# PSUM bank assignment and waits in the last batch's feed-forward tail, with a reordered residual step on the vector queue

A Trainium2 kernel in raw Bass, reviewed for correctness before it was run.

## The reference

~~~python
import numpy as np
import jax
import jax.numpy as jnp
def _softmax(x, axis=-1):
    return jax.nn.softmax(x, axis=axis)
def _gelu(x):
    return jax.nn.gelu(x, approximate=True)
def _silu(x):
    return jax.nn.silu(x)
def _sigmoid(x):
    return jax.nn.sigmoid(x)
def _layernorm(x, axis=-1, eps=1e-05):
    m = jnp.mean(x, axis=axis, keepdims=True)
    v = jnp.var(x, axis=axis, keepdims=True)
    return (x - m) / jnp.sqrt(v + eps)
def _scatter_add(tgt, idx, src, axis=0):
    return tgt.at[idx].add(src)
def _segment_sum(src, seg, n):
    return jax.ops.segment_sum(src, seg, n)
kernel_name = 'mk_adj_preln_d2_adj_r2_2014ed'
def setup_inputs(seed: int=0):
    np.random.seed(seed)
    _w = jnp.asarray
    def _rec_inputs():
        import jax
        import jax.numpy as jnp
        _gk = jax.random.key(seed)
        x = -0.000929 + 1 * jax.random.normal(jax.random.fold_in(_gk, 1), (8, 1024, 256), jnp.float32)
        _a = jax.random.bernoulli(jax.random.fold_in(_gk, 2), 0.015625, (1024, 1024))
        adj = _a.astype(jnp.int32)
        return (x, adj)
    x, adj = _rec_inputs()
    def _L0_gnn_setup():
        import jax, jax.numpy as jnp
        import numpy as np
        B, K, DIN, DOUT = (32, 64, 256, 256)
        key = jax.random.key(seed)
        k1, k2, k3, k4 = jax.random.split(key, 4)
        x = jax.random.normal(k1, (B, K, DIN), dtype=jnp.float32)
        adj = jax.random.randint(k2, (K, K), 0, 2, dtype=jnp.int32)
        W = jax.random.normal(k3, (DOUT, 2 * DIN), dtype=jnp.float32) * 0.02
        b = jax.random.normal(k4, (DOUT,), dtype=jnp.float32) * 0.02
        return {'x': x, 'adj': adj, 'W': W, 'b': b}
    _L0_gnn_all = _L0_gnn_setup()
    _L0_gnn_in = {k: v for k, v in _L0_gnn_all.items() if k in ('W', 'b')}
    del _L0_gnn_all
    def _L1_gnn_setup():
        import jax, jax.numpy as jnp
        import numpy as np
        LEAKY_ALPHA = 0.01
        NEG_INF = -1000000000.0
        LN_EPS = 1e-05
        def _gat_heads(x, adj, W, a):
            O = W.shape[-1]
            Wh = jnp.einsum('bnf,hfo->bhno', x, W)
            f1 = jnp.einsum('bhno,ho->bhn', Wh, a[:, :O])
            f2 = jnp.einsum('bhno,ho->bhn', Wh, a[:, O:])
            e = f1[:, :, :, None] + f2[:, :, None, :]
            e = jnp.where(e > 0, e, LEAKY_ALPHA * e)
            e = jnp.where(adj[None, None] > 0, e, NEG_INF)
            attn = jax.nn.softmax(e, axis=-1)
            return jnp.einsum('bhnm,bhmo->bhno', attn, Wh)
        key = jax.random.key(seed)
        ks = jax.random.split(key, 10)
        B, N, F_in, F_hid, H, F_out, D_ff = (8, 1024, 256, 256, 4, 256, 256)
        s = 0.05
        return {'enc_inputs': jax.random.normal(ks[0], (B, N, F_in), jnp.float32), 'adj': jax.random.randint(ks[1], (N, N), 0, 2, jnp.int32), 'W_heads': jax.random.normal(ks[2], (H, F_in, F_hid), jnp.float32) * s, 'a_heads': jax.random.normal(ks[3], (H, 2 * F_hid), jnp.float32) * s, 'W_out': jax.random.normal(ks[4], (H * F_hid, F_out), jnp.float32) * s, 'a_out': jax.random.normal(ks[5], (2 * F_out,), jnp.float32) * s, 'w1': jax.random.normal(ks[6], (F_out, D_ff), jnp.float32) * s, 'b1': jnp.zeros((D_ff,), jnp.float32), 'w2': jax.random.normal(ks[7], (D_ff, F_out), jnp.float32) * s, 'b2': jnp.zeros((F_out,), jnp.float32), 'ln_gamma': jnp.ones((F_out,), jnp.float32), 'ln_beta': jnp.zeros((F_out,), jnp.float32)}
    _L1_gnn_all = _L1_gnn_setup()
    _L1_gnn_in = {k: v for k, v in _L1_gnn_all.items() if k in ('W_heads', 'a_heads', 'W_out', 'a_out', 'w1', 'b1', 'w2', 'b2', 'ln_gamma', 'ln_beta')}
    del _L1_gnn_all
    return {'x': x, 'adj': adj, 'L0_gnn_W': _L0_gnn_in['W'], 'L0_gnn_b': _L0_gnn_in['b'], 'L1_gnn_W_heads': _L1_gnn_in['W_heads'], 'L1_gnn_a_heads': _L1_gnn_in['a_heads'], 'L1_gnn_W_out': _L1_gnn_in['W_out'], 'L1_gnn_a_out': _L1_gnn_in['a_out'], 'L1_gnn_w1': _L1_gnn_in['w1'], 'L1_gnn_b1': _L1_gnn_in['b1'], 'L1_gnn_w2': _L1_gnn_in['w2'], 'L1_gnn_b2': _L1_gnn_in['b2'], 'L1_gnn_ln_gamma': _L1_gnn_in['ln_gamma'], 'L1_gnn_ln_beta': _L1_gnn_in['ln_beta']}
def reference(x, adj, L0_gnn_W, L0_gnn_b, L1_gnn_W_heads, L1_gnn_a_heads, L1_gnn_W_out, L1_gnn_a_out, L1_gnn_w1, L1_gnn_b1, L1_gnn_w2, L1_gnn_b2, L1_gnn_ln_gamma, L1_gnn_ln_beta):
    import jax
    import jax.numpy as jnp
    def _L0_gnn_ref(x, adj, W, b):
        import jax, jax.numpy as jnp
        import numpy as np
        B, K, DIN, DOUT = (32, 64, 256, 256)
        Din = x.shape[-1]
        Wi, Wj = (W[:, :Din], W[:, Din:])
        mi = jnp.einsum('bkd,od->bko', x, Wi)
        mj = jnp.einsum('bkd,od->bko', x, Wj)
        a = adj.astype(x.dtype)
        deg = a.sum(axis=1)
        out = deg[None, :, None] * (mi + b) + jnp.einsum('ij,bjo->bio', a, mj)
        return out
    def _L1_gnn_ref(enc_inputs, adj, W_heads, a_heads, W_out, a_out, w1, b1, w2, b2, ln_gamma, ln_beta):
        import jax, jax.numpy as jnp
        import numpy as np
        LEAKY_ALPHA = 0.01
        NEG_INF = -1000000000.0
        LN_EPS = 1e-05
        def _gat_heads(x, adj, W, a):
            O = W.shape[-1]
            Wh = jnp.einsum('bnf,hfo->bhno', x, W)
            f1 = jnp.einsum('bhno,ho->bhn', Wh, a[:, :O])
            f2 = jnp.einsum('bhno,ho->bhn', Wh, a[:, O:])
            e = f1[:, :, :, None] + f2[:, :, None, :]
            e = jnp.where(e > 0, e, LEAKY_ALPHA * e)
            e = jnp.where(adj[None, None] > 0, e, NEG_INF)
            attn = jax.nn.softmax(e, axis=-1)
            return jnp.einsum('bhnm,bhmo->bhno', attn, Wh)
        B, N, _ = enc_inputs.shape
        h = jax.nn.elu(_gat_heads(enc_inputs, adj, W_heads, a_heads))
        h = jnp.transpose(h, (0, 2, 1, 3)).reshape(B, N, -1)
        out = _gat_heads(h, adj, W_out[None], a_out[None])[:, 0]
        out = jax.nn.elu(out)
        ffn = jnp.maximum(out @ w1 + b1, 0.0) @ w2 + b2
        y = ffn + out
        mu = jnp.mean(y, axis=-1, keepdims=True)
        var = jnp.var(y, axis=-1, keepdims=True)
        return (y - mu) / jnp.sqrt(var + LN_EPS) * ln_gamma + ln_beta
    h = jnp.maximum(_layernorm(x, axis=-1), 0.0)
    x = x + _L0_gnn_ref(h, adj, L0_gnn_W, L0_gnn_b)
    h = jnp.maximum(_layernorm(x, axis=-1), 0.0)
    x = x + _L1_gnn_ref(h, adj, L1_gnn_W_heads, L1_gnn_a_heads, L1_gnn_W_out, L1_gnn_a_out, L1_gnn_w1, L1_gnn_b1, L1_gnn_w2, L1_gnn_b2, L1_gnn_ln_gamma, L1_gnn_ln_beta)
    return x
_drawn_inputs = setup_inputs
def setup_inputs(seed=0):
    import zlib
    import numpy as np
    out = dict(_drawn_inputs(seed))
    spreads = {'L1_gnn_b1': (0.0, 0.39),
     'L1_gnn_b2': (0.0, 0.1),
     'L1_gnn_ln_gamma': (1.0, 0.2),
     'L1_gnn_ln_beta': (0.0, 0.382)}
    factors = {'L1_gnn_a_heads': 8.0, 'L1_gnn_a_out': 8.0}
    for name, (base, spread) in spreads.items():
        noise = np.random.default_rng([zlib.crc32(name.encode()), seed]).standard_normal(out[name].shape)
        drawn = base * np.exp(spread * noise) if base else spread * noise
        out[name] = jnp.asarray(drawn.astype(out[name].dtype))
    for name, factor in factors.items():
        out[name] = (out[name] * factor).astype(out[name].dtype)
    return out
~~~

## The kernel before

This version passed the check below.

Parts that the change does not touch are left out, as marked.

~~~python
from contextlib import ExitStack
import concourse.bass as bass
from concourse import mybir
ALU = mybir.AluOpType
ACT = mybir.ActivationFunctionType
F32, F16, BF16, I32 = mybir.dt.float32, mybir.dt.float16, mybir.dt.bfloat16, mybir.dt.int32
AX = mybir.AxisListType.X
P = 128
LN_EPS = 1e-5
ALPHA = 0.01
UNIT = 2.0 ** -7
LIN = ALPHA / UNIT
STEP = (1.0 - ALPHA) / UNIT
RATIO = (1.0 - ALPHA) / ALPHA
MASKED = -(2.0 ** 100)
LN_LOG = 11
W_LOG = 13
LN_SCALE = 2.0 ** LN_LOG
WH_LOG = 15 - 4
VAL_SCALE = 2.0 ** (WH_LOG - LN_LOG - W_LOG)
CAT_LOG = 1
F2_SCALE = 2.0 ** -13
VALO_SCALE = 2.0 ** (6 - WH_LOG - W_LOG)
X_SLOTS = 4
PAIR = 2
def build(nc, x, adj, w0, b0, w_heads, a_heads, w_out, a_out, w1, b1, w2, b2, gamma, beta, out):
    B, N, F = x.shape
    H = w_heads.shape[0]
    T = N // P
    KF = F // P
    HF = H * F
    KH = HF // P
    V = F + 2
    NF = 2 * H
    assert H == 4 and T == 8 and KF == 2 and HF == N
    QUADS = {1: T, 2: T // 4}
    UB = 4 * (QUADS[1] + QUADS[2])
    QB = QUADS[1] + QUADS[2]
    DMA = 16
    with ExitStack() as ctx:
        def sb(name, shape, dt, stack=ctx):
            return stack.enter_context(nc.sbuf_tensor(name, shape, dt))
        def sem(name):
            return ctx.enter_context(nc.semaphore(name))
# ... lines 45 to 71 left out
        psum = [ctx.enter_context(nc.psum_tensor(f"ps{i}", [P, 1024], F32)) for i in range(4)]
# ... lines 73 to 105 left out
        def gpsimd_stages(pool):
            def rsqrt(i, s):
                hold(pool, "pool", mv_done[i], s + 1)
                nc.gpsimd.tensor_scalar(rstd[:, :], mv[:, :, 1], LN_EPS, None, ALU.add).then_inc(eps_done[i], 1)
                pool.wait_ge(eps_done[i], s + 1)
                nc.gpsimd.tensor_tensor(rstd[:, :], rstd[:, :], half_neg[:, :], ALU.pow).then_inc(pow_done[i], 1)
# ... lines 112 to 115 left out
        def scalar_stages(act):
            def h0(s):
                act.wait_ge(yn_done[LN_X], s + 1)
                nc.scalar.activation(hs_hi[:, :], yy[:, :, :].rearrange("p t f -> p (t f)"), ACT.Relu).then_inc(h0hi_done, 1)
            def z_out(s, k):
                act.wait_ge(z_ps, s * 4 + 2 * k + 1)
                nc.scalar.activation(cat16[:, 0, KF + k, :], psum[2 * k][:, :], ACT.Copy, scale=2.0 ** CAT_LOG / LN_SCALE).then_inc(cat_act, 1)
                act.wait_ge(z_ps, s * 4 + 2 * k + 2)
                nc.scalar.activation(cat16[:, 0, k, :], psB[:, :], ACT.Copy, scale=2.0 ** CAT_LOG / LN_SCALE).then_inc(cat_act, 1)
            def h1(s, k):
                act.wait_ge(h1_ps, s * 2 + k + 1)
                nc.scalar.activation(h1_hi[:, k, :], psD[:, :], ACT.Relu).then_inc(h1hi_done, 1)
            return h0, z_out, h1
        def vector_stages(dve):
# ... lines 130 to 159 left out
            def z_out(s, k):
                for i, (to, bank) in enumerate(((KF + k, psum[2 * k]), (k, psB))):
                    dve.wait_ge(cat_act, s * 4 + 2 * k + i + 1)
                    nc.vector.scalar_tensor_tensor(cat16[:, 1, to, :], bank[:, :], 2.0 ** CAT_LOG / LN_SCALE, cat16[:, 0, to, :],
                                                   ALU.mult, ALU.subtract).then_inc(cat_dve, 1)
            def x1(s, i):
                dve.wait_ge(x1_done, s * 3 + 1)
                dve.wait_ge(x1_ps, s * 2 + i + 1)
                to = xx[:, i * half:(i + 1) * half, :]
                nc.vector.scalar_tensor_tensor(to, psum[i][:, :].rearrange("p (t f) -> p t f", f=F), sc0[:, 1:2], to,
                                               ALU.mult, ALU.add).then_inc(x1_done, 1)
            def stats_x1(s, t0):
                hold(dve, "dve", x1_done, s * 3 + (3 if t0 else 2))
                stats_of(LN_X1, lambda t: xx[:, t, :], t0)
# ... lines 174 to 180 left out
        def tensor_stages(pe):
            def product(to, pairs):
                for i, (lhsT, rhs) in enumerate(pairs):
                    last = nc.tensor.matmul(to, lhsT, rhs, start=i == 0, stop=i == len(pairs) - 1)
# ... lines 185 to 193 left out
            def d(s, k):
# ... lines 195 to 198 left out
                last.then_inc(z_ps, 1)
            def x1(s, i, t0, n):
                if i == 0 and t0 == 0:
                    pe.wait_ge(cat_dve, s * 4 + 4)
# ... lines 203 to 215 left out
        with ExitStack() as tmp:
# ... lines 217 to 257 left out
            with nc.Block() as block:
                @block.sync
                def _(sp):
# ... lines 261 to 267 left out
                    sp.dma_start(beta_bc[:, :], beta.partition_broadcast(P)).then_inc(c_in, DMA)
                    sp.dma_start(b1_col[:, :], b1.rearrange("(k p) -> p k", p=P), allow_slow_non_contiguous=True).then_inc(c_in, DMA)
                    sp.dma_start(w1_sb[:, :, :], w1.rearrange("(k p) n -> p k n", p=P)).then_inc(c_in, DMA)
                    sp.dma_start(w2_sb[:, :, :], w2.rearrange("(k p) n -> p k n", p=P)).then_inc(c_in, DMA)
                    sp.wait_ge(c_in, 7 * DMA)
                @block.gpsimd
                def _(pool):
                    rsqrt = gpsimd_stages(pool)
                    nc.gpsimd.memset(ident[:, :], 0.0).then_inc(zero_done, 1)
                    nc.gpsimd.memset(ident16[:, :], 0.0).then_inc(zero_done, 1)
                    nc.gpsimd.memset(half_neg[:, :], -0.5)
# ... lines 279 to 300 left out
                def _(act):
                    h0, z_out, h1 = scalar_stages(act)
                    for it in range(T):
                        act.wait_ge(adj_in[it // 2], DMA)
                        nc.scalar.activation(adj16[:, it, :], adj_i[:, it, :], ACT.Copy, accum_out=deg[:, it:it + 1]).then_inc(adj16_done, 1)
                    for it in range(0, T, 2):
                        if it == 4:
# ... lines 308 to 311 left out
                    act.wait_ge(sc0_done, 1)
                    nc.scalar.activation(w0_hi[:, :, :].rearrange("p k n -> p (k n)"), psC[:, :], ACT.Copy, scale=sc0[:, 0:1]).then_inc(w0hi_done, 1)
                    z_out(0, 0)
                    z_out(0, 1)
# ... lines 316 to 418 left out
                def _(pe):
# ... lines 420 to 435 left out
                    pe.wait_ge(at_dve, T // 2)
                    product(psD[:, 512:1024], [(ones[:, :], sq0[:, k * 2 * F:(k + 1) * 2 * F]) for k in range(KF)]).then_inc(norm0_ps, 1)
                    pe.wait_ge(at_act, T // 2)
                    z(0, 0, 0)
# ... lines 440 to 453 left out
                    product(psD[:, 512:512 + NF], [(ones[:, :], sqa[:, k * NF:(k + 1) * NF]) for k in range(KF)])
                    product(psD[:, 512 + NF:512 + NF + 2], [(ones[:, :], sqa[:, 16 + 2 * k:18 + 2 * k]) for k in range(KH)]).then_inc(norm_ps, 1)
                    h1(0, 0)
                    h1(0, 1)
# ... lines 458 to 486 left out
        x1_dram = nc.dram_tensor("x1_rows", [B, N, F], F32).ap()
# ... lines 488 to 497 left out
        proj_ps, valohi_done = sem("proj_ps"), sem("valohi_done")
        o2t_ps, o2t_act, o2t_dve = sem("o2t_ps"), sem("o2t_act"), sem("o2t_dve")
        ff1_ps, ff1_done, ff2_ps = sem("ff1_ps"), sem("ff1_done"), sem("ff2_ps")
        gain_done = sem("gain_done")
        b2_done, beta_done, ffn_done, fin_done = sem("b2_done"), sem("beta_done"), sem("ffn_done"), sem("fin_done")
        def segment(eng, b, layer, quad, hooks=None):
            g0 = b * QB + (0 if layer == 1 else QUADS[1])
# ... lines 505 to 508 left out
                for u in range(4):
                    quad(g0 + q, q, False, u)
                    for step in hooks.get((q, u), ()):
                        step()
            for q in range(-2, min(lo, nq + 2)):
                static(q)
            if hi > lo:
                with eng.Fori(lo, hi) as l:
                    for u in range(4):
                        quad(g0 + l, l, True, u)
            for q in range(max(lo, hi), nq + 2):
                static(q)
        def batches(eng, body):
            body(0, False, True)
            with eng.Fori(1, B - 1) as b:
                body(b, True, True)
            body(B - 1, True, False)
        wh_bank = [psum[jt % 2] for jt in range(T - 1)] + [psC]
        rows_ahead, rows_behind = {2: 0, 3: 1, 4: 2, 5: 4, 6: 6}, {4: 3, 5: 5, 6: 7}
        def wh_steps(tile, row, hooks, i0=0, i1=2 * T):
            for i in range(i0, i1):
                tile(i)
                if i in rows_ahead:
                    row(rows_ahead[i])
                for step in hooks.get(i, ()):
                    step()
                if i in rows_behind:
                    row(rows_behind[i])
        def live(layer, l, full, d, u=0):
            return full or 0 <= 4 * l + u + d < 4 * QUADS[layer]
        def cols(l, width, size, offset=0):
            return bass.ds(l * width + offset, size)
        block = ctx.enter_context(nc.Block())
        @block.sync
        def _(sp):
            def load(to, src, b, s):
                sp.dma_start(to[:, :, :], tokens(src, b)).then_inc(s, DMA)
# ... lines 546 to 562 left out
        def _(pool):
# ... lines 564 to 567 left out
            def add_b2(p, i):
                pool.wait_ge(o2t_ps, p * 2 + 2)
                nc.gpsimd.tensor_tensor(o2t[i], o2t[i], b2_bc[:, :].unsqueeze(1).to_broadcast([P, T // 2, F]), ALU.add).then_inc(b2_done, 1)
            def add_beta(p):
                pool.wait_ge(x1_back, p * DMA + DMA)
                nc.gpsimd.tensor_tensor(xx[:, :, :], xx[:, :, :], beta_bc[:, :].unsqueeze(1).to_broadcast([P, T, F]), ALU.add).then_inc(beta_done, 1)
            def gain(p, i):
                pool.wait_ge(yn_done[LN_Y], p * 2 + i // 2 + 1)
# ... lines 576 to 582 left out
            def body(b, has_prev, has_next):
                pool.wait_ge(f2c_done, b * (T + 1) + 1)
                for jt in range(T):
                    if jt:
                        pool.wait_ge(bc_ps, b * 2 * T + jt)
                    nc.gpsimd.tensor_tensor(diag[:, 0, :].rearrange("p (h n) -> p h n", h=H), ident16[:, :].unsqueeze(1).to_broadcast([P, H, P]),
                                            f2c[:, 0, jt * H:(jt + 1) * H].unsqueeze(2).to_broadcast([P, H, P]), ALU.mult).then_inc(diag_done, 1)
                    if has_prev and jt in (3, 5):
                        add_b2(b - 1, (jt - 3) // 2)
                if has_prev:
# ... lines 593 to 602 left out
                    hooks[1][(6, 3)] = [lambda: rsqrt(LN_X, b + 1)]
                    hooks[2][(0, 1)] = [lambda: rsqrt(LN_X1, b + 1)]
                for layer in (1, 2):
                    def quad(g, l, full, u, layer=layer):
                        n = g * 4
                        if live(layer, l, full, 2, u):
                            pool.wait_ge(r_done, n + u + 3)
                            nc.gpsimd.tensor_tensor(rr[:, u % PAIR, :], rr[:, u % PAIR, :], xr[:, (u + 2) % X_SLOTS, :],
                                                    ALU.add).then_inc(z_done, 1)
                    segment(pool, b, layer, quad, hooks[layer])
            batches(pool, body)
            add_b2(B - 1, 0)
            add_b2(B - 1, 1)
            add_beta(B - 1)
            rsqrt(LN_Y, B - 1)
        @block.scalar
        def _(act):
            h0, z_out, h1 = scalar_stages(act)
            def o2_out(p):
                act.wait_ge(o2t_ps, p * 2 + 1)
                nc.scalar.activation(o2T[:, 0, :], psD[:, :], ACT.Copy).then_inc(o2t_act, 1)
            def hidden(p, k):
                act.wait_ge(ff1_ps, p * 2 + k + 1)
                nc.scalar.activation(ffT[k], psD[:, :], ACT.Relu, bias=b1_col[:, k:k + 1]).then_inc(ff1_done, 1)
            def body(b, has_prev, has_next):
                def wh(i):
                    if i % 2:
                        act.wait_ge(wh_ps, b * T + i // 2 + 1)
                        nc.scalar.activation(val_hi[:, i // 2, :, 0:F], wh_bank[i // 2][:, :].rearrange("p (h f) -> p h f", h=H),
                                             ACT.Copy, scale=VAL_SCALE).then_inc(whhi_done, 1)
                def row(jt):
                    act.wait_ge(bc_ps, b * 2 * T + jt + 1)
                    nc.scalar.activation(cat[:, :, jt * P:(jt + 1) * P], psC[:, jt % 2 * 512:(jt % 2 + 1) * 512].rearrange("p (h n) -> p h n", h=H),
                                         ACT.Copy, scale=scale(S_ROW)).then_inc(f2_ready, 1)
                wh_steps(wh, row, {1: [lambda: o2_out(b - 1)], 4: [lambda: hidden(b - 1, 0)], 5: [lambda: hidden(b - 1, 1)]} if has_prev else {},
                         0, 8)
                hooks = {1: {(-1, 2): [lambda: wh(9), lambda: wh(11)], (-1, 3): [lambda: wh(13)]}, 2: {}}
                if has_next:
                    hooks[1][(7, 2)] = [lambda: h0(b + 1)]
                    hooks[1][(8, 2)] = [lambda: z_out(b + 1, 0)]
                    hooks[1][(9, 0)] = [lambda: z_out(b + 1, 1)]
                    hooks[2][(1, 1)] = [lambda: h1(b + 1, 0)]
                    hooks[2][(1, 3)] = [lambda: h1(b + 1, 1)]
                for layer in (1, 2):
                    def quad(g, l, full, u, layer=layer):
                        n = g * 4
                        s0 = 0 if layer == 1 else 4 * T
                        def rectify():
                            if live(layer, l, full, 2, u):
# ... lines 652 to 654 left out
                                act.wait_ge(p_done, n + u + 1 + PAIR)
                                nc.scalar.activation(rr[:, m % PAIR, :], xr[:, m, :], ACT.Relu, bias=f1[:, cols(l + dq, 4, 1, m)],
                                                     scale=RATIO).then_inc(r_done, 1)
                        post = layer == 1 and live(layer, l, full, -8)
                        if u == 0 and post:
                            act.wait_ge(ht_ps, b * T + l)
                            act.wait_ge(proj_ps, b * T + l - 1)
                            nc.scalar.activation(ht_hi, psD[:, :], ACT.Copy, scale=scale(S_H)).then_inc(hthi_done, 1)
                        if u == 3 and post:
                            act.wait_ge(bc_ps, b * 2 * T + T + l - 1)
                            nc.scalar.activation(f2o[:, cols(l - 2, P, P)], psD[:, 512:512 + P], ACT.Copy).then_inc(f2_ready, 1)
                        rectify()
                        def copy_hi():
                            if live(layer, l, full, 0, u):
                                act.wait_ge(pt_ps, n + u + 1)
                                act.wait_ge(mm_done, n + u + 1)
                                nc.scalar.activation(pt_hi[:, u % PAIR, :], psum[u % PAIR][:, :], ACT.Copy).then_inc(hi_done, 1)
                        def softmax():
                            if live(layer, l, full, 1, u):
# ... lines 674 to 676 left out
                                act.wait_ge(z_done, n + u + 2 + X_SLOTS)
                                nc.scalar.activation(pr[:, m % PAIR, :], rr[:, m % PAIR, :], ACT.Exp, bias=shift[:, cols(l + dq, 4, 1, s0 + m)],
                                                     scale=UNIT).then_inc(p_done, 1)
                        if not full and l == 0 and u == 0:
                            softmax()
                            if layer == 1:
                                wh(2 * T - 1)
                            copy_hi()
                        else:
                            copy_hi()
                            if u == 1 and post:
                                act.wait_ge(proj_ps, b * T + l)
                                nc.scalar.activation(valo_hi[:, cols(l - 2, V, F)], psD[:, 0:F], ACT.Copy, scale=VALO_SCALE).then_inc(valohi_done, 1)
                            softmax()
                        if u < 2 and live(layer, l, full, -4):
                            act.wait_ge(y_done, n + u * PAIR)
                            if u == 0:
                                act.wait_ge(ht_ps, b * T + l if layer == 1 else b * T + T + 1)
                            nc.scalar.activation(eq[:, u * 2 * F:(u + 1) * 2 * F], yq[:, u * 2 * F:(u + 1) * 2 * F], ACT.Exp).then_inc(exp_done, 1)
                    segment(act, b, layer, quad, hooks[layer])
            act.sem_inc(p_done, PAIR)
            act.wait_ge(ones_done, 1)
            batches(act, body)
            act.wait_ge(out_done, B * DMA)
            o2_out(B - 1)
            hidden(B - 1, 0)
            hidden(B - 1, 1)
        @block.vector
        def _(dve):
            stats_of, means_of, normalise, h0, add_bias, z_out, x1, stats_x1, stats_x, h1 = vector_stages(dve)
            def o2_out(p):
                dve.wait_ge(o2t_ps, p * 2 + 2)
                nc.vector.tensor_copy(o2T[:, 1, :], psD[:, :]).then_inc(o2t_dve, 1)
            def ffn(p, i):
                dve.wait_ge(b2_done, p * 2 + i + 1)
                dve.wait_ge(ff2_ps, p * 2 + i + 1)
                nc.vector.tensor_tensor(o2[i], psD[:, :], o2[i], ALU.add).then_inc(ffn_done, 1)
            def stats_y(p, i):
                hold(dve, "dve", ffn_done, p * 2 + i + 1)
                stats_of(LN_Y, lambda t: o2t[t // half][:, t % half, :], i * half)
            def normalise_y(p, i):
                dve.wait_ge(mv_done[LN_Y], p + 1)
                dve.wait_ge(pow_done[LN_Y], p + 1)
                for t in range(i * half, (i + 1) * half):
                    last = nc.vector.tensor_scalar(yy[:, t, :], o2t[i][:, t % half, :], mv[:, t, 0:1], rstd[:, t:t + 1], ALU.subtract, ALU.mult)
                last.then_inc(yn_done[LN_Y], 1)
            def gain(p, i):
                dve.wait_ge(mv_done[LN_Y], p + 1)
                for t in range(i * half, (i + 1) * half):
                    last = nc.vector.scalar_tensor_tensor(yy[:, t, :], o2t[i][:, t % half, :], mv[:, t, 0:1], gamma_bc[:, :], ALU.subtract, ALU.mult)
                last.then_inc(yn_done[LN_Y], 1)
            def finish(p, i):
                dve.wait_ge(yn_done[LN_Y], p * 2 + i + 1)
                dve.wait_ge(pow_done[LN_Y], p + 1)
                dve.wait_ge(beta_done, p + 1)
                for t in range(i * half, (i + 1) * half):
                    last = nc.vector.scalar_tensor_tensor(yy[:, t, :], yy[:, t, :], rstd[:, t:t + 1], xx[:, t, :], ALU.mult, ALU.add)
                if i:
                    last.then_inc(fin_done, 1)
            def body(b, has_prev, has_next):
# ... lines 737 to 762 left out
                if has_prev:
                    o2_out(b - 1)
                row(3)
                row(4)
# ... lines 767 to 770 left out
                if has_prev:
                    ffn(b - 1, 0)
                hooks = {1: {(-2, 3): [lambda: wh(7)], (-1, 1): [lambda: wh(9)], (-1, 2): [lambda: wh(11), lambda: wh(13), lambda: wh(15)]}, 2: {}}
                if has_prev:
                    p = b - 1
                    hooks[1].update({
                        (-1, 0): [lambda: stats_y(p, 0)],
                        (-1, 2): [lambda: ffn(p, 1), lambda: wh(11), lambda: stats_y(p, 1), lambda: wh(13), lambda: means_of(LN_Y, p), lambda: wh(15)],
                        (0, 3): [lambda: normalise_y(p, 0)], (1, 0): [lambda: normalise_y(p, 1)],
                    })
                if has_next:
                    s = b + 1
                    hooks[1].update({
                        (6, 0): [lambda: stats_x(s, 0)], (6, 3): [lambda: stats_x(s, half), lambda: means_of(LN_X, s)],
                        (7, 0): [lambda: normalise(LN_X, s, 0)], (7, 1): [lambda: normalise(LN_X, s, half)], (7, 3): [lambda: h0(s)],
                        (8, 0): [add_bias], (8, 2): [lambda: z_out(s, 0)], (9, 0): [lambda: z_out(s, 1)],
                    })
                    hooks[2].update({
                        (-1, 2): [lambda: x1(s, 0), lambda: stats_x1(s, 0)], (-1, 3): [lambda: x1(s, 1)],
                        (0, 1): [lambda: stats_x1(s, half), lambda: means_of(LN_X1, s)], (0, 2): [lambda: normalise(LN_X1, s, 0)],
                        (0, 3): [lambda: normalise(LN_X1, s, half)], (1, 2): [lambda: h1(s, 0)], (2, 0): [lambda: h1(s, 1)],
                    })
                for layer in (1, 2):
                    def quad(g, l, full, u, layer=layer):
                        n = g * 4
                        s0 = 0 if layer == 1 else 4 * T
                        def masked_row(u=u):
                            if not live(layer, l, full, 5, u):
                                return
                            m, dq = (u + 5) % 4, (u + 5) // 4
                            if layer == 1 and m == 0:
                                dve.wait_ge(x_done, n + 8)
                                dve.sem_inc(held["dve"], 1)
                                nc.vector.tensor_copy(mask_row[:, :], mask_add[:, cols(l + 2, N, N)]).then_inc(row_done, 1)
                            hold(dve, "dve", bias_done, g + dq + 1)
                            hold(dve, "dve", z_done, n + u + 6)
                            if layer == 1:
                                if m == 0:
                                    if not full and l == -2:
                                        hold(dve, "dve", f2_ready, b * 2 * T + T)
                                    hold(dve, "dve", row_done, b * T + l + 3)
                                row, f2 = mask_row[:, :], cat[:, m, :]
                            else:
                                if m == 0 and l == -2:
                                    hold(dve, "dve", f2_ready, b * 2 * T + 2 * T)
                                tile = 4 * (l + dq) + m
                                row, f2 = mask_add[:, tile * N:(tile + 1) * N], f2o[:, :]
                            nc.vector.tensor_tensor_reduce(out=xr[:, m, :], in0=f2, in1=row, scale=1.0, scalar=MASKED * 2,
                                                           op0=ALU.add, op1=ALU.max, accum_out=mx[:, m:m + 1]).then_inc(x_done, 1)
                        def maxima():
                            f1 = (f1h if layer == 1 else f1o)[:, cols(l + 1, 4, 4)]
                            dve.wait_ge(x_done, n + 9)
                            nc.vector.scalar_tensor_tensor(zt[:, 0, :], mx[:, :], RATIO, f1, ALU.mult, ALU.add).then_inc(zt_done, 1)
                            dve.wait_ge(zt_done, g * 2 + 3)
                            nc.vector.scalar_tensor_tensor(zt[:, 1, :], zt[:, 0, :], 0.0, mx[:, :], ALU.max, ALU.add).then_inc(zt_done, 1)
                            dve.wait_ge(zt_done, g * 2 + 4)
                            nc.vector.tensor_scalar(shift[:, cols(l + 1, 4, 4, s0)], zt[:, 1, :], -UNIT, None, ALU.mult).then_inc(bias_done, 1)
# ... lines 828 to 840 left out
                        if live(layer, l, full, -2, u):
                            k = (u - 2) % 4
                            o = psC[:, (k % PAIR) * 512:(k % PAIR) * 512 + F + 1]
                            dve.wait_ge(mm_done, n + u - 1 + PAIR)
                            nc.vector.reciprocal(rden[:, k:k + 1], o[:, F:F + 1]).then_inc(rden_done, 1)
                            dve.wait_ge(rden_done, n + u - 1)
                            nc.vector.tensor_scalar(yq[:, k * F:(k + 1) * F], o[:, 0:F], rden[:, k:k + 1], scale(S_HINV if layer == 1 else S_OINV),
                                                    ALU.mult, ALU.mult).then_inc(y_done, 1)
                        if u == 2 and live(layer, l, full, 4):
                            maxima()
                        if u in (1, 2) and live(layer, l, full, -4):
                            part = slice((u - 1) * 2 * F, u * 2 * F)
                            dve.wait_ge(exp_done, g * 2 + u - 2)
                            nc.vector.tensor_scalar(eq[:, part], eq[:, part], 1.0, -1.0, ALU.min, ALU.add).then_inc(em1_done, 1)
                            dve.wait_ge(em1_done, g * 2 + u - 2)
                            to = (eq if layer == 1 else o2[l - 1])[:, part]
                            nc.vector.scalar_tensor_tensor(to, yq[:, part], 0.0, eq[:, part], ALU.max, ALU.add).then_inc(elu_done, 1)
                        if u == 1 and post:
                            dve.wait_ge(valohi_done, b * T + l - 1)
                            nc.vector.scalar_tensor_tensor(valo_lo[:, cols(l - 2, V, F)], psD[:, 0:F], VALO_SCALE, valo_hi[:, cols(l - 2, V, F)],
                                                           ALU.mult, ALU.subtract)
                            nc.vector.tensor_scalar(f1o[:, cols(l - 2, 1, 1)], psD[:, F:F + 1], scale(S_FO1), None, ALU.mult)
                            nc.vector.tensor_scalar(f2oc[:, :], psD[:, F + 1:F + 2], scale(S_FO2), None, ALU.mult).then_inc(f2c_done, 1)
                            dve.wait_ge(f2c_done, b * (T + 1) + l)
                            nc.vector.tensor_scalar(diag_o[:, :], ident[:, :], f2oc[:, :], None, ALU.mult).then_inc(diag_done, 1)
                    segment(dve, b, layer, quad, hooks[layer])
            dve.sem_inc(lo_done, PAIR)
            dve.sem_inc(y_done, PAIR)
            dve.sem_inc(bias_done, 1)
            dve.sem_inc(x_done, 1)
            batches(dve, body)
            dve.wait_ge(out_done, B * DMA)
            o2_out(B - 1)
            ffn(B - 1, 0)
            ffn(B - 1, 1)
            stats_y(B - 1, 0)
            stats_y(B - 1, 1)
            means_of(LN_Y, B - 1)
            gain(B - 1, 0)
            gain(B - 1, 1)
            finish(B - 1, 0)
            finish(B - 1, 1)
        @block.tensor
        def _(pe):
            product, z, d, x1, h1 = tensor_stages(pe)
            def o2_T(p, k):
                pe.wait_ge(elu_done, (p * QB + QB) * 2)
                if k == 1:
                    pe.wait_ge(o2t_act, p + 1)
                for t in range(T):
                    last = nc.tensor.transpose(psD[:, t * P:(t + 1) * P], o2t[t // 4][:, t % 4, k * P:(k + 1) * P], ident[:, :])
                last.then_inc(o2t_ps, 1)
            def ff1(p, m):
                pe.wait_ge(o2t_dve, p + 1)
                if m == 1:
                    pe.wait_ge(ff1_done, p * 2 + 1)
                for c in range(2):
                    last = product(psD[:, c * 512:(c + 1) * 512],
                                   [(w1_sb[:, k, m * P:(m + 1) * P], o2T[:, k, c * 512:(c + 1) * 512]) for k in range(KF)])
                last.then_inc(ff1_ps, 1)
            def ff2(p, i):
                pe.wait_ge(ff1_done, p * 2 + 2)
                if i == 1:
                    pe.wait_ge(ffn_done, p * 2 + 1)
                for t in range(T // 2):
                    tok = slice((i * 4 + t) * P, (i * 4 + t + 1) * P)
                    last = product(psD[:, t * F:(t + 1) * F], [(ffT[k][:, tok], w2_sb[:, k, :]) for k in range(KF)])
                last.then_inc(ff2_ps, 1)
            def body(b, has_prev, has_next):
                pe.wait_ge(h1_done, b * 2 + 2)
                three = [(h1_hi, wh_hi), (h1_hi, wh_lo), (h1_lo, wh_hi)]
                for jt in range(T):
                    tok = slice(jt * P, (jt + 1) * P)
                    last = product(psD[:, jt * NF:(jt + 1) * NF], [(h[:, k, tok], w[:, k, HF:HF + NF]) for k in range(KF) for h, w in three])
                last.then_inc(f_ps, 1)
                def wh(i):
                    jt, c = i // 2, i % 2
                    tok = slice(jt * P, (jt + 1) * P)
                    if 2 <= jt < T - 1 and c == 0:
                        pe.wait_ge(wh_done, b * T + jt - 1)
                    if jt == T - 1 and c == 0:
                        pe.wait_ge(f2_ready, b * 2 * T + T)
                    last = product(wh_bank[jt][:, c * 512:(c + 1) * 512],
                                   [(h[:, k, tok], w[:, k, c * 512:(c + 1) * 512]) for k in range(KF) for h, w in three])
                    if c:
                        last.then_inc(wh_ps, 1)
                def row(jt):
# ... lines 928 to 932 left out
                    pe.wait_ge(diaglo_done, b * T + jt + 1)
                    product(psC[:, jt % 2 * 512:(jt % 2 + 1) * 512], [(ones16[:, :], diag[:, part, :]) for part in (0, 1)]).then_inc(bc_ps, 1)
                p = b - 1
                wh_steps(wh, row, {
                    1: [lambda: pe.wait_ge(f2c_done, b * (T + 1) + 1), lambda: o2_T(p, 0)],
                    3: [lambda: o2_T(p, 1)], 4: [lambda: ff1(p, 0)], 5: [lambda: ff1(p, 1)], 6: [lambda: ff2(p, 0)], 9: [lambda: ff2(p, 1)],
                } if has_prev else {})
# ... lines 940 to 953 left out
                for layer in (1, 2):
                    def quad(g, l, full, u, layer=layer):
# ... lines 956 to 964 left out
                        if live(layer, l, full, -1, u):
# ... lines 966 to 972 left out
                            for t in range(T):
                                vh = val_hi[:, t, m, 0:F + 1] if layer == 1 else valo_hi[:, t * V:t * V + F + 1]
                                vl = val_lo[:, t, m, 0:F] if layer == 1 else valo_lo[:, t * V:t * V + F]
                                nc.tensor.matmul(o[:, 0:F + 1], hi[:, t * P:(t + 1) * P], vh, start=t == 0, stop=False)
                                nc.tensor.matmul(o[:, 0:F], hi[:, t * P:(t + 1) * P], vl, start=False, stop=False)
                            pe.wait_ge(lo_done, n + u + PAIR)
                            for t in range(T):
                                vh = val_hi[:, t, m, 0:F + 1] if layer == 1 else valo_hi[:, t * V:t * V + F + 1]
                                last = nc.tensor.matmul(o[:, 0:F + 1], lo[:, t * P:(t + 1) * P], vh, start=False, stop=t == T - 1)
                            last.then_inc(mm_done, 1)
                        if u == 2 and layer == 1 and live(layer, l, full, -8):
                            pe.wait_ge(diag_done, b * 2 * T + T + l - 1)
                            nc.tensor.matmul(psD[:, 512:512 + P], ones[:, :], diag_o[:, :], start=True, stop=True).then_inc(bc_ps, 1)
                        if u == 0 and layer == 1 and live(layer, l, full, -8):
                            pe.wait_ge(ht_done, b * T + l - 1)
                            product(psD[:, 0:V], [(h[:, k * P:(k + 1) * P], w[:, k, :]) for k in range(KH)
                                                  for h, w in ((ht_hi, wo_hi), (ht_hi, wo_lo), (ht_lo, wo_hi))]).then_inc(proj_ps, 1)
                        if u == 3 and layer == 1 and live(layer, l, full, -4):
                            pe.wait_ge(elu_done, g * 2)
                            pe.wait_ge(f2_ready, b * 2 * T + T + l - 1)
                            for k in range(KH):
                                last = nc.tensor.transpose(psD[:, k * P:(k + 1) * P], eq[:, k * P:(k + 1) * P], ident[:, :])
                            last.then_inc(ht_ps, 1)
                    segment(pe, b, layer, quad, hooks[layer])
            pe.sem_inc(mm_done, PAIR)
            pe.sem_inc(ht_ps, 1)
            pe.sem_inc(proj_ps, 1)
            batches(pe, body)
            o2_T(B - 1, 0)
            o2_T(B - 1, 1)
            ff1(B - 1, 0)
            ff1(B - 1, 1)
            ff2(B - 1, 0)
            ff2(B - 1, 1)
_INS = ['x', 'adj', 'L0_gnn_W', 'L0_gnn_b', 'L1_gnn_W_heads', 'L1_gnn_a_heads', 'L1_gnn_W_out', 'L1_gnn_a_out',
        'L1_gnn_w1', 'L1_gnn_b1', 'L1_gnn_w2', 'L1_gnn_b2', 'L1_gnn_ln_gamma', 'L1_gnn_ln_beta']
def kernel(**inputs):
    import numpy as np
    import concourse.bacc as bacc
    from concourse.bass_utils import run_bass_kernel_spmd
    nc = bacc.Bacc("TRN2", target_bir_lowering=False, num_devices=1)
    arrays, args = {}, []
    for name in _INS:
        a = np.ascontiguousarray(inputs[name])
        arrays[f"in_{name}"] = a
        args.append(nc.dram_tensor(f"in_{name}", a.shape, mybir.dt.from_np(a.dtype), kind="ExternalInput").ap())
    out = nc.dram_tensor("out", arrays["in_x"].shape, F32, kind="ExternalOutput").ap()
    build(nc, *args, out)
    r = run_bass_kernel_spmd(nc, [arrays], core_ids=[0])
    return r.results[0]["out"]
~~~

## The change

After the last batch no attention work is left, so the PSUM tensors `psA`, `psB` and `psC` are idle while the feed-forward tail runs entirely through `psD`. The change spreads the tail's two transposes, two hidden products and two output products over all four tensors through `last_banks`. It drops the waits that only kept `psD` from being overwritten, so that PE, ACT and DVE can overlap. DVE also interleaves each half's statistics with its add, and `x1(s, 1)` moves one quad step earlier in layer 2.

~~~diff
--- before.py
+++ after.py
@@ -523,8 +523,9 @@
             with eng.Fori(1, B - 1) as b:
                 body(b, True, True)
             body(B - 1, True, False)
         wh_bank = [psum[jt % 2] for jt in range(T - 1)] + [psC]
+        last_banks = ((psD, psB), (psA, psC))
         rows_ahead, rows_behind = {2: 0, 3: 1, 4: 2, 5: 4, 6: 6}, {4: 3, 5: 5, 6: 7}
         def wh_steps(tile, row, hooks, i0=0, i1=2 * T):
             for i in range(i0, i1):
                 tile(i)
@@ -617,14 +618,14 @@
             rsqrt(LN_Y, B - 1)
         @block.scalar
         def _(act):
             h0, z_out, h1 = scalar_stages(act)
-            def o2_out(p):
+            def o2_out(p, bank=psD):
                 act.wait_ge(o2t_ps, p * 2 + 1)
-                nc.scalar.activation(o2T[:, 0, :], psD[:, :], ACT.Copy).then_inc(o2t_act, 1)
-            def hidden(p, k):
+                nc.scalar.activation(o2T[:, 0, :], bank[:, :], ACT.Copy).then_inc(o2t_act, 1)
+            def hidden(p, k, bank=psD):
                 act.wait_ge(ff1_ps, p * 2 + k + 1)
-                nc.scalar.activation(ffT[k], psD[:, :], ACT.Relu, bias=b1_col[:, k:k + 1]).then_inc(ff1_done, 1)
+                nc.scalar.activation(ffT[k], bank[:, :], ACT.Relu, bias=b1_col[:, k:k + 1]).then_inc(ff1_done, 1)
             def body(b, has_prev, has_next):
                 def wh(i):
                     if i % 2:
                         act.wait_ge(wh_ps, b * T + i // 2 + 1)
@@ -698,20 +699,20 @@
             act.wait_ge(ones_done, 1)
             batches(act, body)
             act.wait_ge(out_done, B * DMA)
             o2_out(B - 1)
-            hidden(B - 1, 0)
-            hidden(B - 1, 1)
+            for i, (bank, bank1) in enumerate(last_banks):
+                hidden(B - 1, i, bank1)
         @block.vector
         def _(dve):
             stats_of, means_of, normalise, h0, add_bias, z_out, x1, stats_x1, stats_x, h1 = vector_stages(dve)
-            def o2_out(p):
+            def o2_out(p, bank=psD):
                 dve.wait_ge(o2t_ps, p * 2 + 2)
-                nc.vector.tensor_copy(o2T[:, 1, :], psD[:, :]).then_inc(o2t_dve, 1)
-            def ffn(p, i):
+                nc.vector.tensor_copy(o2T[:, 1, :], bank[:, :]).then_inc(o2t_dve, 1)
+            def ffn(p, i, bank=psD):
                 dve.wait_ge(b2_done, p * 2 + i + 1)
                 dve.wait_ge(ff2_ps, p * 2 + i + 1)
-                nc.vector.tensor_tensor(o2[i], psD[:, :], o2[i], ALU.add).then_inc(ffn_done, 1)
+                nc.vector.tensor_tensor(o2[i], bank[:, :], o2[i], ALU.add).then_inc(ffn_done, 1)
             def stats_y(p, i):
                 hold(dve, "dve", ffn_done, p * 2 + i + 1)
                 stats_of(LN_Y, lambda t: o2t[t // half][:, t % half, :], i * half)
             def normalise_y(p, i):
@@ -785,9 +786,9 @@
                         (7, 0): [lambda: normalise(LN_X, s, 0)], (7, 1): [lambda: normalise(LN_X, s, half)], (7, 3): [lambda: h0(s)],
                         (8, 0): [add_bias], (8, 2): [lambda: z_out(s, 0)], (9, 0): [lambda: z_out(s, 1)],
                     })
                     hooks[2].update({
-                        (-1, 2): [lambda: x1(s, 0), lambda: stats_x1(s, 0)], (-1, 3): [lambda: x1(s, 1)],
+                        (-1, 2): [lambda: x1(s, 0), lambda: stats_x1(s, 0), lambda: x1(s, 1)],
                         (0, 1): [lambda: stats_x1(s, half), lambda: means_of(LN_X1, s)], (0, 2): [lambda: normalise(LN_X1, s, 0)],
                         (0, 3): [lambda: normalise(LN_X1, s, half)], (1, 2): [lambda: h1(s, 0)], (2, 0): [lambda: h1(s, 1)],
                     })
                 for layer in (1, 2):
@@ -869,43 +870,42 @@
             dve.sem_inc(bias_done, 1)
             dve.sem_inc(x_done, 1)
             batches(dve, body)
             dve.wait_ge(out_done, B * DMA)
-            o2_out(B - 1)
-            ffn(B - 1, 0)
-            ffn(B - 1, 1)
-            stats_y(B - 1, 0)
-            stats_y(B - 1, 1)
+            o2_out(B - 1, last_banks[1][0])
+            for i, (bank, bank1) in enumerate(last_banks):
+                ffn(B - 1, i, bank)
+                stats_y(B - 1, i)
             means_of(LN_Y, B - 1)
             gain(B - 1, 0)
             gain(B - 1, 1)
             finish(B - 1, 0)
             finish(B - 1, 1)
         @block.tensor
         def _(pe):
             product, z, d, x1, h1 = tensor_stages(pe)
-            def o2_T(p, k):
+            def o2_T(p, k, bank=psD):
                 pe.wait_ge(elu_done, (p * QB + QB) * 2)
-                if k == 1:
+                if k == 1 and bank is psD:
                     pe.wait_ge(o2t_act, p + 1)
                 for t in range(T):
-                    last = nc.tensor.transpose(psD[:, t * P:(t + 1) * P], o2t[t // 4][:, t % 4, k * P:(k + 1) * P], ident[:, :])
+                    last = nc.tensor.transpose(bank[:, t * P:(t + 1) * P], o2t[t // 4][:, t % 4, k * P:(k + 1) * P], ident[:, :])
                 last.then_inc(o2t_ps, 1)
-            def ff1(p, m):
+            def ff1(p, m, bank=psD):
                 pe.wait_ge(o2t_dve, p + 1)
-                if m == 1:
+                if m == 1 and bank is psD:
                     pe.wait_ge(ff1_done, p * 2 + 1)
                 for c in range(2):
-                    last = product(psD[:, c * 512:(c + 1) * 512],
+                    last = product(bank[:, c * 512:(c + 1) * 512],
                                    [(w1_sb[:, k, m * P:(m + 1) * P], o2T[:, k, c * 512:(c + 1) * 512]) for k in range(KF)])
                 last.then_inc(ff1_ps, 1)
-            def ff2(p, i):
+            def ff2(p, i, bank=psD):
                 pe.wait_ge(ff1_done, p * 2 + 2)
-                if i == 1:
+                if i == 1 and bank is psD:
                     pe.wait_ge(ffn_done, p * 2 + 1)
                 for t in range(T // 2):
                     tok = slice((i * 4 + t) * P, (i * 4 + t + 1) * P)
-                    last = product(psD[:, t * F:(t + 1) * F], [(ffT[k][:, tok], w2_sb[:, k, :]) for k in range(KF)])
+                    last = product(bank[:, t * F:(t + 1) * F], [(ffT[k][:, tok], w2_sb[:, k, :]) for k in range(KF)])
                 last.then_inc(ff2_ps, 1)
             def body(b, has_prev, has_next):
                 pe.wait_ge(h1_done, b * 2 + 2)
                 three = [(h1_hi, wh_hi), (h1_hi, wh_lo), (h1_lo, wh_hi)]
@@ -997,14 +997,14 @@
             pe.sem_inc(mm_done, PAIR)
             pe.sem_inc(ht_ps, 1)
             pe.sem_inc(proj_ps, 1)
             batches(pe, body)
-            o2_T(B - 1, 0)
-            o2_T(B - 1, 1)
-            ff1(B - 1, 0)
-            ff1(B - 1, 1)
-            ff2(B - 1, 0)
-            ff2(B - 1, 1)
+            for i, (bank, bank1) in enumerate(last_banks):
+                o2_T(B - 1, i, bank)
+            for i, (bank, bank1) in enumerate(last_banks):
+                ff1(B - 1, i, bank1)
+            for i, (bank, bank1) in enumerate(last_banks):
+                ff2(B - 1, i, bank)
 _INS = ['x', 'adj', 'L0_gnn_W', 'L0_gnn_b', 'L1_gnn_W_heads', 'L1_gnn_a_heads', 'L1_gnn_W_out', 'L1_gnn_a_out',
         'L1_gnn_w1', 'L1_gnn_b1', 'L1_gnn_w2', 'L1_gnn_b2', 'L1_gnn_ln_gamma', 'L1_gnn_ln_beta']
 def kernel(**inputs):
     import numpy as np
~~~

## The check

The check is the build for the chip, then a run in the instruction-level simulator with its race detector on. The run must end, and the outputs must be finite and agree with the reference within bounds. The ways it can end:

A. it passes
B. a data race: two accesses to the same memory (SBUF, PSUM or DRAM) that nothing orders, a PSUM bank conflict among them
C. a semaphore race: a wait that different increments can meet, or an increment or clear that is not ordered with a wait and can change what the wait sees
D. deadlock or hang: instructions wait on each other for ever, whether the build finds the cycle, the simulator stops, or the run times out
E. NaN or inf turns up in an output or on the way
F. wrong values: finite, but they differ from the reference by more than the check allows
G. a read of memory that was never written or still holds another tile's data, or an access out of bounds
H. the build refuses the kernel: no space, an operand or instruction that the hardware rules do not allow, or a check of the builder such as low-precision accumulation
I. the chip stops the program with an error

## The review, before the run

**Bank routing.** With `last_banks = ((psD, psB), (psA, psC))`, PE transposes into `psD` and then `psA`. ACT `o2_out` reads `psD` by default, and DVE reads `last_banks[1][0]`, which is `psA`. `ff1` writes `psB` and `psC`, and `hidden` reads the same two. `ff2` writes `psD` and `psA`, and `ffn` reads the same two. Every writer and reader agree, and the shapes are unchanged.

**Are the extra banks free?** `o2_T` still waits for `elu_done >= (p*QB+QB)*2`, with both transposes behind it.
- The last DVE reads of `psC` precede the exps and the final ELU, so that count covers them.
- The `hi` and `lo` copies out of `psum[0]` and `psum[1]` were waited for by PE before the last attention matmuls.

**Reuse inside the tail.**
- `ff2(0)` rewrites `psD`. ACT's read of it precedes `hidden(0)` and `hidden(1)` on ACT's queue, and PE waits for `ff1_done >= p*2+2`.
- `ff2(1)` rewrites `psA`. DVE's read of it is covered by the `o2t_dve` wait in `ff1`.
- `ff1(1)` goes to `psC`, so skipping `ff1_done >= p*2+1` is sound.
- `ff2(1)` goes to `psA`, so skipping `ffn_done` is sound.

**The remaining dropped wait, in `o2_T`.** `if k == 1 and bank is psD: pe.wait_ge(o2t_act, p + 1)` is now skipped for the tail, because k = 1 runs with `psA`. That wait did two jobs. It protected `psD` from the second transpose, and it was the only point shown where PE learned that ACT had finished writing `o2T[:, 0, :]`.

`ff1` reads `o2T[:, k, ...]` for k = 0 and 1, but it waits only on `pe.wait_ge(o2t_dve, p + 1)`. That increment comes from DVE's `tensor_copy` into `o2T[:, 1, :]`.

Looking for another path from ACT's `o2_out(B - 1)` to PE's `ff1(B - 1, 0)`:
- DVE's `o2_out` waits on `out_done` and `o2t_ps >= p*2+2`. Neither comes from ACT's copy.
- Pool's `add_b2` also waits only on `o2t_ps`.
- `elu_done` covers ACT's earlier exps, not this copy.
- `ff1_done` comes later, because `hidden` itself waits for `ff1_ps`.

Nothing orders ACT's write of `o2T[:, 0, :]` before the k = 0 matmuls of `ff1`.

ACT starts one transpose earlier, unless `out_done` holds both engines back and then releases them together. By the Trainium skill's VectorE page, a PSUM source costs about (172+1024)/1.2 ≈ 1.0 µs on ACT and (120+1024)/0.96 ≈ 1.2 µs on DVE. The data will therefore usually be in place and the values may be right, but timing is not an ordering. A race detector should report ACT's write against PE's read of `o2T`. In the batch loop the default `psD` keeps the wait, so only the tail is exposed.

**Semaphore counts.** The increments are unchanged: two each on `o2t_ps`, `ff1_ps`, `ff1_done`, `ff2_ps` and `ffn_done`, and one each on `o2t_act` and `o2t_dve`. PE may now run both `o2t_ps` increments before ACT's first wait. They come in order from one engine, so `wait_ge` stays sound.

**DVE tail order.** `ffn(0), stats_y(0), ffn(1), stats_y(1)` is the relative order the loop hooks already use. `stats_y(i)` holds for `ffn_done >= p*2+i+1`.

**`x1(s, 1)` moved to (-1, 2).** It follows `stats_x1(s, 0)`, so `x1_done` still goes s*3+1, +2, +3. DVE quad (-1, 3) now comes after it and only builds layer-2 row 4. `maxima` for rows 0–3 is inside quad (-1, 2), ahead of the hook. Row 0's softmax and transpose therefore do not need the delayed row, and no cycle appears, although PE's `x1` hook positions are not shown.

**Numerics and build.** No arithmetic, dtype or allocation changes. Each `product` still opens its own group with `start=i == 0`.

Least trusted place: the `o2t_act` wait in `o2_T`, against the `o2T[:, 0, :]` read in `ff1`.

A 5%, B 89%, C 2%, D 2%, E 0.5%, F 0.5%, G 0.5%, H 0.3%, I 0.2%.

Forecast: B

## The result

The version failed with a data race.

~~~text
RaceCondition: Single-core race (core 0)
READ(yy) without proper synchronization with prior op WRITE(yy) which is Activation instruction #1531, but this READ is only synchronized with Activation instructions through #1530.
Prior Instruction I-2870 : ACT Activation wait:S[o2t_ps]>=15 out=[dt.float32@yy_set:[[2048, 128], [1, 1024]]] in=[dt.float32@ps3_set:[[1024, 128], [1, 1024]], 0, 1, 0] func=ActivationFunctionType.Copy  update:S[o2t_act]++1
Current Instruction I-10396 :  PE Matmult wait:S[o2t_dve]>=8 out=[dt.float32@ps1_set:[[1024, 128], [1, 512]]] in=[dt.float32@yy_set:[[2048, 128], [1, 512]], dt.float32@w1_sb_set:[[512, 128], [1, 128]]] start_tensor_calc=True stop_tensor_calc=False tile_size=(128, 128) tile_position=(0, 0) 
~~~

## The repair

A later version passed the same check. Against the failing version:

~~~diff
--- before.py
+++ after.py
@@ -885,18 +885,19 @@
             product, z, d, x1, h1 = tensor_stages(pe)
             def o2_T(p, k, bank=psD):
                 pe.wait_ge(elu_done, (p * QB + QB) * 2)
                 if k == 1 and bank is psD:
                     pe.wait_ge(o2t_act, p + 1)
                 for t in range(T):
                     last = nc.tensor.transpose(bank[:, t * P:(t + 1) * P], o2t[t // 4][:, t % 4, k * P:(k + 1) * P], ident[:, :])
                 last.then_inc(o2t_ps, 1)
             def ff1(p, m, bank=psD):
+                pe.wait_ge(o2t_act, p + 1)
                 pe.wait_ge(o2t_dve, p + 1)
                 if m == 1 and bank is psD:
                     pe.wait_ge(ff1_done, p * 2 + 1)
                 for c in range(2):
                     last = product(bank[:, c * 512:(c + 1) * 512],
                                    [(w1_sb[:, k, m * P:(m + 1) * P], o2T[:, k, c * 512:(c + 1) * 512]) for k in range(KF)])
                 last.then_inc(ff1_ps, 1)
             def ff2(p, i, bank=psD):
                 pe.wait_ge(ff1_done, p * 2 + 2)
~~~

## Why

**The fault.** ACT fills the first half of the transposed activations with `nc.scalar.activation(o2T[:, 0, :], bank[:, :], ACT.Copy).then_inc(o2t_act, 1)`. DVE fills the second half and raises `o2t_dve`. PE's `ff1` multiplies by both halves, `o2T[:, k, ...]` for k = 0 and 1, but of the two copies it waits only for DVE's, with `pe.wait_ge(o2t_dve, p + 1)`.

Before the change this was enough, because of a wait elsewhere. `o2_T(p, 1)` waited for `o2t_act >= p + 1` before it overwrote `psD`. PE runs in order, so every later `ff1` also came after ACT's copy. One wait gave two orderings: the bank's reuse, and the readiness of the first half of `o2T`.

The change made the wait conditional on the bank as well: `if k == 1 and bank is psD:`. In the tail the loop over `last_banks` calls `o2_T` with k = 0 on `psD` and k = 1 on `psA`. The condition is false both times. The bank no longer needs the wait, but the ordering for `o2T[:, 0, :]` went with it.

**The message, with numbers.** B is 8, so the tail has p = 7.
- ACT's copy waits for `o2t_ps` at 7·2 + 1 = 15. This is `wait:S[o2t_ps]>=15`, with `ps3_set` as its source and `o2t_act` as its update.
- PE's matmul waits for `o2t_dve` at 7 + 1 = 8. This is `wait:S[o2t_dve]>=8`.
- The matmul reads 512 columns of `yy_set`, with `w1_sb` as the other operand and `start_tensor_calc=True`. That fits the k = 0 product of the first `ff1` call, which reads `o2T[:, 0, 0:512]`. The tool's name `yy` shows that `o2T` occupies storage of `yy`.

DVE's copy cannot stand in for ACT's. It waits for `out_done` and for `o2t_ps` at 16, which PE raises itself, and for nothing that follows ACT's copy. PE therefore knows of ACT's progress only up to the instruction before, as the tool says: "only synchronized with Activation instructions through #1530".

**The repair.** The one added line is `pe.wait_ge(o2t_act, p + 1)` at the head of `ff1`. ACT raises `o2t_act` once per batch, so the value 8 is reached only by the tail's copy. The first `ff1` call now starts after that write. This is a true cure: the reader waits for the increment attached to the producing instruction.

It adds no deadlock. Once ACT's queue has reached it, ACT's copy needs only the first transpose and `out_done`, and PE issues both transposes before it reaches `ff1`.

For the loop's calls the line adds no ordering, since `o2_T(p, 1)` on `psD` has already waited. In the tail's second `ff1` call it repeats the first.

**What the repair left alone.** The bank routing, the waits dropped in `ff1` and `ff2`, the interleaved `ffn` and `stats_y`, and the moved `x1(s, 1)` all remain in the version that passed.

**Not settled.** The failing run stopped at this race, so it does not show whether the computed values would have been wrong. Which ACT instruction #1530 is has not been counted out.

## On a chip

The hazard is real on a chip: the Trainium skill's architecture overview says engines run in parallel and synchronise only through semaphores, so PE could load old `yy` bytes as its moving operand and give wrong values with no error. Unless `out_done` releases both copies together, ACT's can become ready one transpose before DVE's and may often finish first, so the harm may be rare; no chip run is shown.

## The review in hindsight

The forecast was right, and the cause was the one the tool named. The deciding step was to ask of the skipped `o2t_act` wait what else it ordered: "That wait did two jobs." The review then named the reads of `o2T` in `ff1`, matched each half of `o2T` to its producer, and looked for another path from ACT's copy to PE through DVE, Pool, `elu_done` and `ff1_done`. Each was ruled out by what it waits for or covers.

It also kept timing apart from ordering. It estimated that ACT would usually finish in time and still forecast a race report instead of wrong values. The extra banks, the tail order on DVE and the moved `x1(s, 1)`, which it judged safe, all stand in the version that passed.

## What to carry to other kernels

When a change gives each step its own buffer and drops the waits that guarded reuse, check every dropped wait for a second ordering it carried. A wait on an in-order queue can also order that queue's later instructions after what it waited for, so a consumer further down may depend on a wait that it does not contain. For each operand of the consumer, name each producing instruction and find the wait that covers it; a wait on one engine's producer says nothing of another engine's that fills the other half of the same tensor, unless a path of waits links the two.
